# A change to a kernel

A Trainium2 kernel in raw Bass. Each change is traced through the code before it is run; then its result is given, and at the end why.

## The inputs

From the reference program:

~~~python
kernel_name = 'mk_gnn_ffn_d1_gnn_r8_50ce30'
~~~

The reference program's inputs, by name, type and shape:

~~~text
x: float32 [6250, 256]
src: int32 [200000]
dst: int32 [200000]
edge_weight: float32 [200000]
edge_weight_n2: float32 [200000]
L0_gnn_gamma: float32 [256]
L0_gnn_beta: float32 [256]
L0_gnn_W_in: float32 [256, 256]
L0_gnn_b_in: float32 [256]
L0_gnn_W_out: float32 [256, 256]
L0_gnn_b_out: float32 [256]
L0_gnn_W_x2i: float32 [512, 512]
L0_gnn_b_x2i: float32 [512]
L0_gnn_W_h2h: float32 [256, 512]
L0_ffn_attention_mask: float32 [8, 1, 1, 512]
L0_ffn_wr: float32 [256, 1]
L0_ffn_br: float32 [1]
L0_ffn_w1: float32 [256, 1024]
L0_ffn_b1: float32 [1024]
L0_ffn_w2: float32 [1024, 256]
L0_ffn_b2: float32 [256]
~~~

## The kernel

This version passes the check below.

~~~python
import numpy as np
import concourse.bass as bass
from concourse import mybir
from contextlib import ExitStack
P = 128
EPS = 1e-5
def gnn_ffn(nc, x, src, dst, iw, ow, gamma, beta, w_in, b_in, w_out, b_out, w_x2i, b_x2i, w_h2h,
            wr, br, w1, b1, w2, b2, out):
    f32, bf16, i32 = mybir.dt.float32, mybir.dt.bfloat16, mybir.dt.int32
    ALU, ACT, AX = mybir.AluOpType, mybir.ActivationFunctionType, mybir.AxisListType
    NODES, D = x.shape
    EDGES = src.shape[0]
    H = w1.shape[1]
    NB = -(-NODES // P)
    LAST = NODES - (NB - 1) * P
    NPAD = NB * P
    TILES = -(-EDGES // P)
    FULL = EDGES // P
    TAIL = EDGES - FULL * P
    G = 4
    GROUPS = -(-(TILES + NB - 1) // G)
    GROUPS += GROUPS % 2
    EC = -(-(GROUPS * G + G) // P)
    NT = EC * P
    CF, REST = FULL // P, FULL % P
    assert EC == CF + 1 and TILES < NT
    TOPK = max(1, NODES // 2) - 1
    XC = 7
    NX = NB // XC
    assert NX * XC == NB and D == 2 * P
    HC = H // P
    records = nc.dram_tensor("edge_records", [NT, 4 * P], f32, kind="Internal").ap()
    feat_in_table = nc.dram_tensor("feat_in_table", [NPAD, D], f32, kind="Internal").ap()
    a_out_tables = [nc.dram_tensor(f"a_out_table{k}", [NPAD + P, D], f32, kind="Internal").ap() for k in range(G)]
    block_list = nc.dram_tensor("pair_blocks", [NT], i32, kind="Internal").ap()
    with ExitStack() as ctx:
        def sem(name):
            return ctx.enter_context(nc.semaphore(name))
        node_h = ctx.enter_context(nc.sbuf_tensor("node_h", [P, NB, D], f32))
        node_f = ctx.enter_context(nc.sbuf_tensor("node_f", [P, NB, D], f32))
        node_a = ctx.enter_context(nc.sbuf_tensor("node_a", [P, NB, D], f32))
        WORK = 15400
        work = ctx.enter_context(nc.sbuf_tensor("work", [P, WORK], f32))
        banks = [ctx.enter_context(nc.psum_tensor(f"bank{i}", [P, 512], f32)) for i in range(8)]
        class Cut:
            def __init__(self, tensor, words, at=0):
                self.tensor, self.words, self.at = tensor, words, at
            def take(self, n):
                a = self.tensor[:, self.at:self.at + n]
                self.at += n
                assert self.at <= self.words, self.at
                return a
        fixed = Cut(work, WORK)
        ident = fixed.take(P)
        ones = fixed.take(P)
        lower = fixed.take(P)
        number = fixed.take(NT // P)
        spare_row = fixed.take(1)
        col_b = fixed.take(P // 2).bitcast(bf16)
        flags = fixed.take(4)
        WORDS_FIXED = fixed.at
        cut = Cut(work, WORK, WORDS_FIXED)
        pair_src = cut.take(NT)
        pair_iw = cut.take(NT)
        pair_ow = cut.take(NT)
        pair_dloc = cut.take(NT // 2).bitcast(bf16)
        pair_block = cut.take(NT).bitcast(i32)
        ring_at = cut.at
        hot = [cut.take(G * P).rearrange("p (u n) -> p u n", u=G) for _ in range(2)]
        hot_iw = [cut.take(G * P).rearrange("p (u n) -> p u n", u=G) for _ in range(2)]
        same_ow = [cut.take(G * P).rearrange("p (u n) -> p u n", u=G) for _ in range(2)]
        eq = cut.take(G * P).rearrange("p (u n) -> p u n", u=G)
        mix = cut.take(G * P).rearrange("p (u n) -> p u n", u=G)
        rows = [cut.take(D) for _ in range(G)]
        out_rows = [cut.take(G * D) for _ in range(2)]
        gather_idx = [cut.take(G).bitcast(i32) for _ in range(2)]
        scatter_idx = [cut.take(G).bitcast(i32) for _ in range(2)]
        earlier = [cut.take(G) for _ in range(2)]
        spare = cut.take(G)
        pre = Cut(work, WORK, ring_at)
        w_io = pre.take(2 * 2 * D).rearrange("p (k n) -> p k n", k=2)
        b_io = pre.take(2 * D)
        gamma_b = pre.take(D)
        beta_b = pre.take(D)
        mean_b = pre.take(D)
        scale_b = pre.take(D)
        tmp_b = pre.take(D)
        sq = [pre.take(D) for _ in range(2)]
        hT = [pre.take(D).rearrange("p (k n) -> p k n", k=2) for _ in range(2)]
        fi_stage = [pre.take(D) for _ in range(2)]
        assert pre.at <= WORK
        stats = node_a[:, 0:2, :].rearrange("p a b -> p (a b)")[:, 0:NB * 6].rearrange("p (t s) -> p t s", t=NB)
        mv = node_a[:, 2, 0:NB * 2].rearrange("p (t s) -> p t s", t=NB)
        rstd = node_a[:, 3, 0:NB]
        edge = Cut(node_f[:, :, :].rearrange("p t d -> p (t d)"), NB * D)
        src_i = edge.take(NT).bitcast(i32).rearrange("p (c e) -> p c e", e=P)
        dst_i = edge.take(NT).bitcast(i32).rearrange("p (c e) -> p c e", e=P)
        iw_f = edge.take(NT).rearrange("p (c e) -> p c e", e=P)
        ow_f = edge.take(NT).rearrange("p (c e) -> p c e", e=P)
        keys = edge.take(NT)
        diag = edge.take(NT).rearrange("p (c e) -> p c e", e=P)
        junk = edge.take(NT)
        key_i = edge.take(EC).bitcast(i32)
        key_f = edge.take(EC)
        tile_f = edge.take(EC)
        tile_i = edge.take(EC).bitcast(i32)
        blk_f = edge.take(EC)
        blk_i = edge.take(EC).bitcast(i32)
        blk_off = edge.take(EC)
        edge2 = Cut(node_a[:, :, :].rearrange("p t d -> p (t d)"), NB * D, 4 * D)
        rec = edge2.take(EC * 4 * P).rearrange("p (c e f) -> p c e f", c=EC, f=4)
        const_ready = sem("const_ready")
        const_dep = sem("const_dep")
        pads_ready = sem("pads_ready")
        edges_in = sem("edges_in")
        x_in = sem("x_in")
        x_pad = sem("x_pad")
        params_in = sem("params_in")
        rec_int = sem("rec_int")
        rec_flt = sem("rec_flt")
        rec_saved = sem("rec_saved")
        diag_ready = sem("diag_ready")
        keys_row = sem("keys_row")
        dve = sem("dve")
        tiles_known = sem("tiles_known")
        blocks_known = sem("blocks_known")
        block_saved = sem("block_saved")
        block_row = sem("block_row")
        rec_back = sem("rec_back")
        dloc_ready = sem("dloc_ready")
        recT = sem("recT")
        rec_done = sem("rec_done")
        node_a_free = sem("node_a_free")
        node_a_zero = sem("node_a_zero")
        tables_zero = sem("tables_zero")
        var_ready = sem("var_ready")
        std_ready = sem("std_ready")
        xhat_ready = sem("xhat_ready")
        colsum = sem("colsum")
        centered = sem("centered")
        sq_ready = sem("sq_ready")
        sq_used = sem("sq_used")
        cvar_ready = sem("cvar_ready")
        cstd_ready = sem("cstd_ready")
        h_ready = sem("h_ready")
        hT_psum = sem("hT_psum")
        hT_ready = sem("hT_ready")
        feat_psum = sem("feat_psum")
        feat_ready = sem("feat_ready")
        fi_saved = [sem(f"fi_saved{i}") for i in range(2)]
        diag_done = sem("diag_done")
        bcast_done = sem("bcast_done")
        sel_done = sem("sel_done")
        sel_own = sem("sel_own")
        gidx_ready = sem("gidx_ready")
        sidx_ready = sem("sidx_ready")
        idx_own = sem("idx_own")
        issued = sem("issued")
        post_own = sem("post_own")
        mix_psum = sem("mix_psum")
        mix_ready = sem("mix_ready")
        out_psum = sem("out_psum")
        out_ready = sem("out_ready")
        in_psum = sem("in_psum")
        in_added = sem("in_added")
        gathered = [sem(f"gathered{u}") for u in range(G)]
        scattered = [sem(f"scattered{u}") for u in range(G)]
        post = Cut(work, WORK, WORDS_FIXED)
        wx = post.take(4 * 2 * D).rearrange("p (k n) -> p k n", k=4)
        wh = post.take(2 * 2 * D).rearrange("p (k n) -> p k n", k=2)
        w1_s = post.take(2 * H).rearrange("p (k n) -> p k n", k=2)
        w2_s = post.take(HC * D).rearrange("p (k n) -> p k n", k=HC)
        bx_b = post.take(2 * D)
        b2_b = post.take(D)
        wr_b = post.take(D)
        br_b = post.take(1)
        b1_c = post.take(HC)
        w_all = post.take(NB)
        small = post.take(NB * 8).rearrange("p (k t) -> p k t", k=8)
        minus_half = post.take(1)
        st6 = [post.take(6) for _ in range(2)]
        mv2 = [post.take(2) for _ in range(2)]
        rs2 = [post.take(1) for _ in range(2)]
        upper = post.take(P)
        u32s = post.take(8).bitcast(i32)
        cnts = post.take(2)
        acc_t = post.take(G * D).rearrange("p (k d) -> p k d", k=G)
        x_t = post.take(D)
        ao = post.take(D)
        aT = post.take(6 * P).rearrange("p (k n) -> p k n", k=6)
        gates = post.take(2 * D)
        th = post.take(2 * D)
        x1 = post.take(D)
        xn = post.take(D)
        assert post.at <= WORK, post.at
        ffn = Cut(node_h[:, :, :].rearrange("p t d -> p (t d)"), NB * D)
        hid = [ffn.take(HC * 512).rearrange("p (k n) -> p k n", k=HC) for _ in range(2)]
        y_t = [ffn.take(D) for _ in range(2)]
        o_t = [ffn.take(D) for _ in range(2)]
        main_done = sem("main_done")
        post_w = sem("post_w")
        acc_in_s = sem("acc_in_s")
        acc_used = sem("acc_used")
        xr_in = sem("xr_in")
        pool_sum = sem("pool_sum")
        ao_ready = sem("ao_ready")
        trans6 = sem("trans6")
        aT_ready = sem("aT_ready")
        gate_psum = sem("gate_psum")
        gate_in = sem("gate_in")
        gate_out = sem("gate_out")
        var2 = sem("var2")
        rs2_ready = sem("rs2_ready")
        xn_ready = sem("xn_ready")
        xnT_psum = sem("xnT_psum")
        xnT_ready = sem("xnT_ready")
        pconst = sem("pconst")
        pconst_dep = sem("pconst_dep")
        w_done = sem("w_done")
        w_padded = sem("w_padded")
        cnt_ready = sem("cnt_ready")
        tot_ready = sem("tot_ready")
        hid_psum = sem("hid_psum")
        hid_ready = sem("hid_ready")
        y_psum = sem("y_psum")
        y_taken = sem("y_taken")
        o_ready = sem("o_ready")
        o_saved = [sem(f"o_saved{i}") for i in range(2)]
        THRESH_ROUNDS = 32
        FG = -(-NB // 4)
        nblk = [min(4, NB - 4 * g) for g in range(FG)]
        block = ctx.enter_context(nc.Block())
        @block.sync
        def _(sp):
            sp.wait_ge(pads_ready, 4)
            for a, s in ((src, src_i), (dst, dst_i), (iw, iw_f), (ow, ow_f)):
                sp.dma_start(s[:, 0:CF, :], a[0:CF * P * P].rearrange("(c q e) -> q c e", q=P, e=P)).then_inc(edges_in, 16)
                sp.dma_start(s[0:REST, CF, :], a[CF * P * P:FULL * P].rearrange("(q e) -> q e", e=P)).then_inc(edges_in, 16)
                sp.dma_start(s[REST:REST + 1, CF, 0:TAIL], a[FULL * P:EDGES].rearrange("(q e) -> q e", q=1)).then_inc(edges_in, 16)
            sp.wait_ge(x_pad, 1)
            whole = x[0:(NB - 1) * P, :].rearrange("(t p) d -> p t d", p=P)
            for c in range(NX):
                n = min(XC, NB - 1 - c * XC)
                sp.dma_start(node_h[:, c * XC:c * XC + n, :], whole[:, c * XC:c * XC + n, :]).then_inc(x_in, 16)
            sp.dma_start(node_h[0:LAST, NB - 1, :], x[(NB - 1) * P:NODES, :]).then_inc(x_in, 16)
            sp.wait_ge(rec_int, 2)
            sp.wait_ge(rec_flt, 2)
            sp.dma_start(records.rearrange("(c q) f -> q c f", q=P), rec.rearrange("p c e f -> p c (e f)")).then_inc(rec_saved, 16)
            sp.wait_ge(blocks_known, 1)
            with nc.allow_non_contiguous_dma(reason="one word per pair"):
                sp.dma_start(block_list.rearrange("(c q) -> q c", q=P), blk_i).then_inc(block_saved, 16)
            sp.wait_ge(block_saved, 16)
            sp.dma_start(pair_block[0:1, :], block_list.rearrange("(a n) -> a n", a=1)).then_inc(block_row, 16)
            sp.wait_ge(node_a_zero, 1)
            for t in a_out_tables:
                sp.dma_start(t[0:NPAD, :].rearrange("(t p) d -> p t d", p=P), node_a[:, :, :]).then_inc(tables_zero, 16)
                sp.dma_start(t[NPAD:NPAD + P, :], node_a[:, 0, :]).then_inc(tables_zero, 16)
            for t in range(NB):
                sp.wait_ge(feat_ready, t + 1)
                sp.dma_start(feat_in_table[t * P:(t + 1) * P, :], fi_stage[t % 2]).then_inc(fi_saved[t % 2], 16)
            sp.wait_ge(main_done, 3)
            sp.dma_start(wx, w_x2i.rearrange("(k p) n -> p k n", p=P)).then_inc(post_w, 16)
            sp.dma_start(wh, w_h2h.rearrange("(k p) n -> p k n", p=P)).then_inc(post_w, 16)
            sp.dma_start(w1_s, w1.rearrange("(k p) n -> p k n", p=P)).then_inc(post_w, 16)
            sp.dma_start(w2_s, w2.rearrange("(k p) n -> p k n", p=P)).then_inc(post_w, 16)
            sp.dma_start(bx_b, b_x2i.partition_broadcast(P)).then_inc(post_w, 16)
            sp.dma_start(b2_b, b2.partition_broadcast(P)).then_inc(post_w, 16)
            sp.dma_start(wr_b, wr.rearrange("d o -> (o d)").partition_broadcast(P)).then_inc(post_w, 16)
            sp.dma_start(br_b, br.partition_broadcast(P)).then_inc(post_w, 16)
            with nc.allow_non_contiguous_dma(reason="b1 by hidden unit"):
                sp.dma_start(b1_c, b1.rearrange("(k p) -> p k", p=P)).then_inc(post_w, 16)
            for t in range(NB):
                n = P if t < NB - 1 else LAST
                if t:
                    sp.wait_ge(acc_used, 2 * t)
                for k in range(G):
                    sp.dma_start(acc_t[:, k, :], a_out_tables[k][t * P:(t + 1) * P, :]).then_inc(acc_in_s, 16)
                sp.dma_start(x_t[0:n, :], x[t * P:t * P + n, :]).then_inc(xr_in, 16)
            for t in range(NB):
                n = P if t < NB - 1 else LAST
                sp.wait_ge(o_ready, t + 1)
                sp.dma_start(out[t * P:t * P + n, :], o_t[t % 2][0:n, :]).then_inc(o_saved[t % 2], 16)
            sp.wait_ge(o_saved[0], 16 * ((NB + 1) // 2))
            sp.wait_ge(o_saved[1], 16 * (NB // 2))
        @block.gpsimd
        def _(pool):
            pool.memset(src_i[:, CF, :], 0).then_inc(pads_ready, 1)
            pool.memset(dst_i[:, CF, :], NPAD - 1).then_inc(pads_ready, 1)
            pool.memset(iw_f[:, CF, :], 0.0).then_inc(pads_ready, 1)
            pool.memset(ow_f[:, CF, :], 0.0).then_inc(pads_ready, 1)
            pool.memset(node_h[:, NB - 1, :], 0.0).then_inc(x_pad, 1)
            pool.memset(ident, 0.0).then_inc(const_dep, 1)
            pool.memset(lower, 1.0).then_inc(const_dep, 1)
            pool.memset(ones, 1.0).then_inc(const_ready, 1)
            pool.iota(number, pattern=[[P, EC]], base=0, channel_multiplier=1,
                      allow_small_or_imprecise_dtypes=True).then_inc(const_ready, 1)
            pool.iota(spare_row, pattern=[[0, 1]], base=NPAD, channel_multiplier=1,
                      allow_small_or_imprecise_dtypes=True).then_inc(const_ready, 1)
            pool.iota(col_b, pattern=[[1, P]], base=0, channel_multiplier=0,
                      allow_small_or_imprecise_dtypes=True).then_inc(const_ready, 1)
            pool.wait_ge(const_dep, 2)
            pool.affine_select(out=ident, in_=ident, pattern=[[-1, P]], compare_op=ALU.not_equal, fill=1.0,
                               base=0, channel_multiplier=1).then_inc(const_ready, 1)
            pool.affine_select(out=lower, in_=lower, pattern=[[-1, P]], compare_op=ALU.is_gt, fill=0.0,
                               base=0, channel_multiplier=1).then_inc(const_ready, 1)
            pool.wait_ge(tiles_known, 1)
            pool.wait_ge(rec_saved, 16)
            for c in range(EC):
                pool.indirect_dma_start(rec[:, c, :, :].rearrange("p e f -> p (e f)"), None, records,
                                        bass.IndirectOffsetOnAxis(tile_i[:, c:c + 1], 0)).then_inc(rec_back, 16)
            pool.wait_ge(node_a_free, 1)
            pool.memset(node_a[:, :, :], 0.0).then_inc(node_a_zero, 1)
            pool.wait_ge(tables_zero, 32 * G)
            pool.wait_ge(fi_saved[0], 16 * ((NB + 1) // 2))
            pool.wait_ge(fi_saved[1], 16 * (NB // 2))
            def gather(g, h, u, first):
                pool.wait_ge(gidx_ready, g + 1)
                if not first:
                    pool.wait_ge(in_psum, G * (g - 1) + u + 1)
                pool.sem_inc(issued, 1)
                pool.indirect_dma_start(rows[u], None, feat_in_table,
                                        bass.IndirectOffsetOnAxis(gather_idx[h][:, u:u + 1], 0)).then_inc(gathered[u], 16)
            def scatter(g, h, u, first):
                pool.wait_ge(sidx_ready, g + 1)
                pool.wait_ge(out_ready, G * g + u + 1)
                if not first:
                    pool.wait_ge(scattered[u], 16 * g)
                pool.sem_inc(issued, 1)
                pool.indirect_dma_start(a_out_tables[u], bass.IndirectOffsetOnAxis(scatter_idx[h][:, u:u + 1], 0),
                                        out_rows[h][:, u * D:(u + 1) * D], None, compute_op=ALU.add).then_inc(scattered[u], 16)
            def turn_of(g, h, first):
                for u in range(G):
                    gather(g, h, u, False)
                    scatter(g - 1, 1 - h, u, first)
            for u in range(G):
                gather(0, 0, u, True)
            turn_of(1, 1, True)
            with pool.Fori(1, GROUPS // 2) as turn:
                for h in range(2):
                    turn_of(turn * 2 + h, h, False)
            for u in range(G):
                scatter(GROUPS - 1, 1, u, False)
            for u in range(G):
                pool.wait_ge(scattered[u], 16 * GROUPS)
            pool.memset(flags[:, 2:3], 0.0).then_inc(main_done, 1)
            pool.wait_ge(main_done, 3)
            pool.memset(upper, 1.0).then_inc(pconst_dep, 1)
            pool.memset(minus_half, -0.5).then_inc(pconst_dep, 1)
            pool.wait_ge(pconst_dep, 2)
            pool.affine_select(out=upper, in_=upper, pattern=[[1, P]], compare_op=ALU.is_gt, fill=0.0,
                               base=0, channel_multiplier=-1).then_inc(pconst, 1)
            for t in range(NB):
                pool.wait_ge(acc_in_s, 16 * G * (t + 1))
                pool.tensor_tensor(out=acc_t[:, 0, :], in0=acc_t[:, 0, :], in1=acc_t[:, 1, :], op=ALU.add).then_inc(pool_sum, 1)
                pool.tensor_tensor(out=acc_t[:, 2, :], in0=acc_t[:, 2, :], in1=acc_t[:, 3, :], op=ALU.add).then_inc(pool_sum, 1)
                pool.wait_ge(var2, t + 1)
                pool.tensor_tensor(out=rs2[t % 2], in0=mv2[t % 2][:, 1:2], in1=minus_half, op=ALU.pow).then_inc(rs2_ready, 1)
            pool.wait_ge(w_done, 1)
            pool.affine_select(out=w_all, in_=w_all, pattern=[[-P, NB]], compare_op=ALU.is_ge, fill=-3.0e38,
                               base=NODES - 1, channel_multiplier=-1).then_inc(w_padded, 1)
        @block.scalar
        def _(act):
            with nc.allow_non_contiguous_dma(reason="parameters"):
                act.dma_start(w_io[:, :, 0:D], w_in.rearrange("(k p) n -> p k n", p=P)).then_inc(params_in, 16)
                act.dma_start(w_io[:, :, D:2 * D], w_out.rearrange("(k p) n -> p k n", p=P)).then_inc(params_in, 16)
                act.dma_start(b_io[:, 0:D], b_in.partition_broadcast(P)).then_inc(params_in, 16)
                act.dma_start(b_io[:, D:2 * D], b_out.partition_broadcast(P)).then_inc(params_in, 16)
                act.dma_start(gamma_b, gamma.partition_broadcast(P)).then_inc(params_in, 16)
                act.dma_start(beta_b, beta.partition_broadcast(P)).then_inc(params_in, 16)
            act.wait_ge(edges_in, 16 * 12)
            nc.scalar.activation(rec[:, :, :, 2], iw_f, ACT.Copy).then_inc(rec_flt, 1)
            nc.scalar.activation(rec[:, :, :, 3], ow_f, ACT.Copy).then_inc(rec_flt, 1)
            for c in range(EC):
                act.wait_ge(recT, c + 1)
                b = banks[4 + c % 4]
                s = slice(c * P, (c + 1) * P)
                nc.scalar.activation(pair_src[:, s], b[:, 0:P], ACT.Copy)
                nc.scalar.activation(pair_dloc[:, s], b[:, P:2 * P], ACT.Copy)
                nc.scalar.activation(pair_iw[:, s], b[:, 2 * P:3 * P], ACT.Copy)
                nc.scalar.activation(pair_ow[:, s], b[:, 3 * P:4 * P], ACT.Copy).then_inc(rec_done, 1)
            act.wait_ge(var_ready, 1)
            nc.scalar.activation(rstd, rstd, ACT.Sqrt).then_inc(std_ready, 1)
            for t in range(NB):
                act.wait_ge(centered, t // XC + 1)
                if t >= 2:
                    act.wait_ge(sq_used, t - 1)
                nc.scalar.activation(sq[t % 2], node_h[:, t, :], ACT.Square).then_inc(sq_ready, 1)
            act.wait_ge(cvar_ready, 1)
            nc.scalar.activation(tmp_b, tmp_b, ACT.Sqrt).then_inc(cstd_ready, 1)
            for t in range(NB):
                act.wait_ge(hT_psum, t + 1)
                if t >= 2:
                    act.wait_ge(feat_psum, t - 1)
                nc.scalar.activation(hT[t % 2], banks[t % 2][:, 0:D].rearrange("p (k n) -> p k n", k=2),
                                     ACT.Copy).then_inc(hT_ready, 1)
            def group(g, h, first):
                act.wait_ge(mix_psum, g + 1)
                if not first:
                    act.wait_ge(out_psum, G * g)
                nc.scalar.activation(mix, banks[1][:, :].rearrange("p (u n) -> p u n", u=G), ACT.Copy).then_inc(mix_ready, 1)
                for u in range(0, G, 2):
                    act.wait_ge(out_psum, G * g + u + 2)
                    if first is False:
                        act.wait_ge(scattered[u], 16 * (g - 1))
                        act.wait_ge(scattered[u + 1], 16 * (g - 1))
                    nc.scalar.activation(out_rows[h][:, u * D:(u + 2) * D], banks[2 + u // 2][:, :],
                                         ACT.Copy).then_inc(out_ready, 2)
            group(0, 0, True)
            group(1, 1, None)
            with act.Fori(1, GROUPS // 2) as turn:
                for h in range(2):
                    group(turn * 2 + h, h, False)
            for t in range(NB):
                act.wait_ge(trans6, t + 1)
                if t:
                    act.wait_ge(gate_psum, t)
                nc.scalar.activation(aT[:, 0:4, :], banks[0][:, :].rearrange("p (k n) -> p k n", k=4), ACT.Copy)
                nc.scalar.activation(aT[:, 4:6, :], banks[1][:, 0:2 * P].rearrange("p (k n) -> p k n", k=2),
                                     ACT.Copy).then_inc(aT_ready, 1)
                act.wait_ge(gate_in, t + 1)
                nc.scalar.activation(th[:, 0:D], gates[:, 0:D], ACT.Tanh, scale=0.5)
                nc.scalar.activation(th[:, D:2 * D], gates[:, D:2 * D], ACT.Tanh).then_inc(gate_out, 1)
                act.wait_ge(xnT_psum, t + 1)
                nc.scalar.activation(node_a[:, t, :], banks[3][:, 0:D], ACT.Copy).then_inc(xnT_ready, 1)
            k = 0
            for g in range(FG):
                n = nblk[g] * P
                for c in range(HC):
                    act.wait_ge(hid_psum, k + 1)
                    if g >= 2 and c == 0:
                        act.wait_ge(y_psum, 4 * (g - 1))
                    nc.scalar.activation(hid[g % 2][:, c, 0:n], banks[4 + k % 2][:, 0:n], ACT.Gelu_apprx_tanh,
                                         bias=b1_c[:, c:c + 1]).then_inc(hid_ready, 1)
                    k += 1
        @block.vector
        def _(v):
            chain = [0]
            def own(ins):
                chain[0] += 1
                ins.then_inc(dve, 1)
                v.wait_ge(dve, chain[0])
            v.wait_ge(edges_in, 16 * 12)
            nc.vector.tensor_copy(rec[:, :, :, 0], src_i).then_inc(rec_int, 1)
            nc.vector.tensor_copy(rec[:, :, :, 1], dst_i).then_inc(rec_int, 1)
            own(nc.vector.tensor_scalar(key_i, dst_i[:, :, 0], 7, None, ALU.logical_shift_right))
            v.wait_ge(const_ready, 6)
            own(nc.vector.tensor_tensor(key_f, key_i, number, ALU.add))
            own(nc.vector.memset(key_f[0:1, 0:1], 0.0))
            nc.vector.tensor_tensor(diag, ident.unsqueeze(1).to_broadcast([P, EC, P]),
                                    key_f.unsqueeze(2).to_broadcast([P, EC, P]), ALU.mult).then_inc(diag_ready, 1)
            v.wait_ge(keys_row, 1)
            for b in range(4):
                n = min(512, NT - 512 * b)
                ins = nc.vector.tensor_copy(keys[:, 512 * b:512 * b + n], banks[b][:, 0:n])
            own(ins)
            for c in range(EC):
                own(nc.vector.tensor_scalar(junk, keys, number[:, c:c + 1], 0.0, ALU.is_le, ALU.add,
                                            accum_out=tile_f[:, c:c + 1]))
            own(nc.vector.tensor_scalar(tile_f, tile_f, -1.0, None, ALU.add))
            nc.vector.tensor_copy(tile_i, tile_f).then_inc(tiles_known, 1)
            own(nc.vector.tensor_tensor(blk_f, number, tile_f, ALU.subtract))
            nc.vector.tensor_copy(blk_i, blk_f).then_inc(blocks_known, 1)
            own(nc.vector.tensor_scalar(blk_off, blk_f, float(P), None, ALU.mult))
            v.wait_ge(rec_back, 16 * EC)
            nc.vector.tensor_tensor(rec[:, :, :, 1], rec[:, :, :, 1], blk_off.unsqueeze(2).to_broadcast([P, EC, P]),
                                    ALU.subtract).then_inc(dloc_ready, 1)
            v.wait_ge(x_in, 16 * (NX + 1))
            for t in range(NB):
                ins = nc.vector.bn_stats(stats[:, t, :], node_h[:, t, :])
            own(ins)
            for t in range(NB):
                ins = nc.vector.bn_aggr(mv[:, t, :], stats[:, t, :])
            own(ins)
            nc.vector.tensor_scalar(rstd, mv[:, :, 1], EPS, None, ALU.add).then_inc(var_ready, 1)
            v.wait_ge(std_ready, 1)
            own(nc.vector.reciprocal(rstd, rstd))
            for t in range(NB):
                nc.vector.tensor_scalar(node_h[:, t, :], node_h[:, t, :], mv[:, t, 0:1], rstd[:, t:t + 1],
                                        ALU.subtract, ALU.mult).then_inc(xhat_ready, 1)
            v.wait_ge(params_in, 16 * 6)
            v.wait_ge(colsum, 1)
            own(nc.vector.tensor_scalar(mean_b, banks[0][:, 0:D], 1.0 / NODES, None, ALU.mult))
            v.wait_ge(xhat_ready, NB)
            for c in range(NX):
                s = node_h[:, c * XC:(c + 1) * XC, :]
                nc.vector.tensor_tensor(s, s, mean_b.unsqueeze(1).to_broadcast([P, XC, D]),
                                        ALU.subtract).then_inc(centered, 1)
            v.wait_ge(colsum, 2)
            nc.vector.tensor_scalar(tmp_b, banks[1][:, 0:D], 1.0 / NODES, EPS, ALU.mult, ALU.add).then_inc(cvar_ready, 1)
            v.wait_ge(cstd_ready, 1)
            own(nc.vector.reciprocal(scale_b, tmp_b))
            own(nc.vector.tensor_tensor(scale_b, scale_b, gamma_b, ALU.mult))
            v.wait_ge(sq_ready, NB)
            for c in range(NX):
                s = node_h[:, c * XC:(c + 1) * XC, :]
                own(nc.vector.tensor_tensor(s, s, scale_b.unsqueeze(1).to_broadcast([P, XC, D]), ALU.mult))
                nc.vector.tensor_tensor(s, s, beta_b.unsqueeze(1).to_broadcast([P, XC, D]),
                                        ALU.add).then_inc(h_ready, 1)
            v.wait_ge(rec_done, EC)
            nc.vector.memset(flags[:, 0:1], 0.0).then_inc(node_a_free, 1)
            for t in range(NB):
                v.wait_ge(feat_psum, t + 1)
                b = banks[2 + t % 2]
                if t >= 2:
                    v.wait_ge(fi_saved[t % 2], 16 * (t // 2))
                nc.vector.tensor_tensor(node_f[:, t, :], b[:, D:2 * D], b_io[:, D:2 * D], ALU.add)
                nc.vector.tensor_tensor(fi_stage[t % 2], b[:, 0:D], b_io[:, 0:D], ALU.add).then_inc(feat_ready, 1)
            v.wait_ge(fi_saved[0], 16 * ((NB + 1) // 2))
            v.wait_ge(fi_saved[1], 16 * (NB // 2))
            v.wait_ge(node_a_zero, 1)
            def cols(a, g):
                return a[:, bass.ds(g * G, G)]
            def wide(a):
                return a.unsqueeze(2).to_broadcast([P, G, P])
            def rows4(a):
                return a.unsqueeze(1).to_broadcast([P, G, P])
            def spread(g, first):
                if not first:
                    v.wait_ge(sel_own, 4 * g)
                nc.vector.tensor_tensor(eq, rows4(ident), wide(cols(pair_src, g)), ALU.mult).then_inc(diag_done, 1)
            def select(g, h, first):
                if not first:
                    v.wait_ge(in_psum, G * (g - 1))
                nc.vector.tensor_scalar(gather_idx[h], cols(pair_src, g), 0.0, None, ALU.add).then_inc(gidx_ready, 1)
                nc.vector.tensor_tensor(hot[h], rows4(col_b), wide(cols(pair_dloc, g)), ALU.is_equal).then_inc(sel_own, 1)
                v.wait_ge(bcast_done, g + 1)
                nc.vector.tensor_tensor(eq, banks[0][:, :].rearrange("p (u n) -> p u n", u=G), wide(cols(pair_src, g)),
                                        ALU.is_equal).then_inc(sel_own, 1)
                v.wait_ge(sel_own, 4 * g + 2)
                nc.vector.tensor_tensor(hot_iw[h], hot[h], wide(cols(pair_iw, g)), ALU.mult)
                nc.vector.tensor_tensor(same_ow[h], eq, wide(cols(pair_ow, g)), ALU.mult).then_inc(sel_done, 1)
                v.wait_ge(sel_done, g + 1)
                nc.vector.tensor_tensor(eq, eq, rows4(lower), ALU.mult).then_inc(sel_own, 1)
                v.wait_ge(sel_own, 4 * g + 3)
                nc.vector.tensor_reduce(earlier[h], eq, AX.X, ALU.max).then_inc(sel_own, 1)
                v.wait_ge(sel_own, 4 * g + 4)
            def index(g, h, first):
                if first is False:
                    for u in range(G):
                        v.wait_ge(scattered[u], 16 * (g - 1))
                nc.vector.tensor_scalar(spare, earlier[h], spare_row[:, 0:1], None, ALU.mult).then_inc(idx_own, 1)
                v.wait_ge(idx_own, g + 1)
                nc.vector.tensor_tensor(scatter_idx[h], spare, cols(pair_src, g), ALU.max).then_inc(sidx_ready, 1)
            def add(g, blocks):
                for u in range(G):
                    v.wait_ge(in_psum, G * g + u // 2 * 2 + 2)
                    if not (isinstance(g, int) and g == 0 and u == 0):
                        v.wait_ge(in_added, G * g + u)
                    a = node_a[:, bass.ds(blocks[u], 1), :].rearrange("p a d -> p (a d)")
                    nc.vector.tensor_tensor(a, a, banks[4 + u // 2][:, (u % 2) * D:(u % 2 + 1) * D],
                                            ALU.add).then_inc(in_added, 1)
            def load_blocks(g):
                return [v.value_load(pair_block[0:1, bass.ds(g * G + u, 1)], min_val=0, max_val=NB - 1) for u in range(G)]
            def turn_of(g, h, first):
                spread(g + 1, False)
                select(g + 1, 1 - h, first)
                index(g, h, first)
                add(g, load_blocks(g))
            v.wait_ge(rec_done, EC)
            v.wait_ge(block_row, 16)
            spread(0, True)
            select(0, 0, True)
            turn_of(0, 0, True)
            turn_of(1, 1, None)
            with v.Fori(1, GROUPS // 2) as turn:
                for h in range(2):
                    turn_of(turn * 2 + h, h, False)
            nc.vector.memset(flags[:, 1:2], 0.0).then_inc(main_done, 1)
            v.wait_ge(post_w, 16 * 9)
            v.wait_ge(main_done, 3)
            post = [0]
            def link(ins):
                post[0] += 1
                ins.then_inc(post_own, 1)
                v.wait_ge(post_own, post[0])
            for t in range(NB):
                v.wait_ge(pool_sum, 2 * t + 2)
                if t:
                    v.wait_ge(trans6, t)
                nc.vector.tensor_tensor(ao, acc_t[:, 0, :], acc_t[:, 2, :], ALU.add).then_inc(ao_ready, 1)
                v.wait_ge(gate_psum, t + 1)
                nc.vector.tensor_tensor(gates, banks[2][:, :], bx_b, ALU.add).then_inc(gate_in, 1)
                v.wait_ge(gate_out, t + 1)
                new = th[:, D:2 * D]
                link(nc.vector.tensor_tensor(x1, node_h[:, t, :], new, ALU.subtract))
                link(nc.vector.scalar_tensor_tensor(x1, th[:, 0:D], 1.0, x1, ALU.add, ALU.mult))
                link(nc.vector.scalar_tensor_tensor(x1, x1, 0.5, new, ALU.mult, ALU.add))
                v.wait_ge(xr_in, 16 * (t + 1))
                n = P if t < NB - 1 else LAST
                link(nc.vector.tensor_tensor(x1[0:n, :], x1[0:n, :], x_t[0:n, :], ALU.add))
                link(nc.vector.bn_stats(st6[t % 2], x1))
                link(nc.vector.bn_aggr(mv2[t % 2], st6[t % 2]))
                nc.vector.tensor_scalar(mv2[t % 2][:, 1:2], mv2[t % 2][:, 1:2], EPS, None, ALU.add).then_inc(var2, 1)
                v.wait_ge(rs2_ready, t + 1)
                if t:
                    v.wait_ge(xnT_psum, t)
                nc.vector.tensor_scalar(xn, x1, mv2[t % 2][:, 0:1], rs2[t % 2], ALU.subtract, ALU.mult).then_inc(xn_ready, 1)
                v.wait_ge(xn_ready, t + 1)
                link(nc.vector.scalar_tensor_tensor(gates[:, 0:D], xn, 1.0, wr_b, ALU.mult, ALU.mult,
                                                    accum_out=w_all[:, t:t + 1]))
                nc.vector.tensor_tensor(node_f[:, t, :], x1, xn, ALU.add).then_inc(acc_used, 2)
            link(nc.vector.tensor_scalar(w_all, w_all, br_b, None, ALU.add))
            nc.vector.memset(flags[:, 3:4], 0.0).then_inc(w_done, 1)
            v.wait_ge(w_padded, 1)
            cur, cand, msk, bits = (u32s[:, k:k + 1] for k in range(4))
            link(nc.vector.memset(cur, 0))
            for r in range(THRESH_ROUNDS):
                bit = 1 << (31 - r)
                bit = bit - (1 << 32) if r == 0 else bit
                link(nc.vector.tensor_scalar(cand, cur, bit, None, ALU.bitwise_or))
                link(nc.vector.tensor_scalar(msk, cand, 31, None, ALU.arith_shift_right))
                link(nc.vector.tensor_scalar(msk, msk, -1, -(1 << 31), ALU.bitwise_xor, ALU.bitwise_or))
                link(nc.vector.tensor_tensor(bits, cand, msk, ALU.bitwise_xor))
                nc.vector.tensor_scalar(small[:, 0, :], w_all, bits.bitcast(f32), 0.0, ALU.is_ge, ALU.add,
                                        accum_out=cnts[:, 0:1]).then_inc(cnt_ready, 1)
                v.wait_ge(tot_ready, r + 1)
                link(nc.vector.tensor_scalar(msk, banks[6][:, 0:1], float(TOPK), -1.0, ALU.is_ge, ALU.mult))
                link(nc.vector.tensor_scalar(msk, msk, bit, None, ALU.bitwise_and))
                link(nc.vector.tensor_tensor(cur, cur, msk, ALU.bitwise_or))
            link(nc.vector.tensor_scalar(msk, cur, 31, None, ALU.arith_shift_right))
            link(nc.vector.tensor_scalar(msk, msk, -1, -(1 << 31), ALU.bitwise_xor, ALU.bitwise_or))
            link(nc.vector.tensor_tensor(bits, cur, msk, ALU.bitwise_xor))
            thr = bits.bitcast(f32)
            above, equal, incl, rank, pick = (small[:, k, :] for k in range(1, 6))
            link(nc.vector.tensor_scalar(above, w_all, thr, 0.0, ALU.is_gt, ALU.add, accum_out=cnts[:, 0:1]))
            nc.vector.tensor_scalar(equal, w_all, thr, None, ALU.is_equal).then_inc(cnt_ready, 1)
            v.wait_ge(tot_ready, THRESH_ROUNDS + 1)
            link(nc.vector.tensor_copy(pick, banks[6][:, 64:64 + NB]))
            link(nc.vector.memset(small[:, 6, :], 0.0))
            link(nc.vector.tensor_tensor_scan(incl, pick, small[:, 6, :], 0.0, ALU.add, ALU.add))
            link(nc.vector.tensor_tensor(incl, incl, pick, ALU.subtract))
            link(nc.vector.tensor_tensor(rank, incl, banks[6][:, 128:128 + NB], ALU.add))
            link(nc.vector.tensor_scalar(rank, rank, banks[6][:, 0:1], None, ALU.add))
            link(nc.vector.scalar_tensor_tensor(pick, rank, float(TOPK), equal, ALU.is_lt, ALU.mult))
            link(nc.vector.tensor_tensor(pick, pick, above, ALU.add))
            link(nc.vector.tensor_tensor(w_all, w_all, pick, ALU.mult))
            for t in range(NB):
                v.wait_ge(y_psum, t + 1)
                b = banks[2 + t % 2][:, 0:D]
                nc.vector.tensor_tensor(y_t[t % 2], b, b2_b, ALU.add).then_inc(y_taken, 1)
                v.wait_ge(y_taken, t + 1)
                if t >= 2:
                    v.wait_ge(o_saved[t % 2], 16 * (t // 2))
                nc.vector.scalar_tensor_tensor(o_t[t % 2], y_t[t % 2], w_all[:, t:t + 1], node_f[:, t, :],
                                               ALU.mult, ALU.add).then_inc(o_ready, 1)
        @block.tensor
        def _(pe):
            mm, tr = nc.tensor.matmul, nc.tensor.transpose
            pe.wait_ge(const_ready, 6)
            pe.wait_ge(diag_ready, 1)
            flat = diag.rearrange("p c e -> p (c e)")
            for b in range(4):
                n = min(512, NT - 512 * b)
                ins = mm(banks[b][:, 0:n], ones, flat[:, 512 * b:512 * b + n], start=True, stop=True)
            ins.then_inc(keys_row, 1)
            pe.wait_ge(dloc_ready, 1)
            for c in range(EC):
                if c >= 4:
                    pe.wait_ge(rec_done, c - 3)
                for f in range(4):
                    ins = tr(banks[4 + c % 4][:, f * P:(f + 1) * P], rec[:, c, :, f], ident)
                ins.then_inc(recT, 1)
            for t in range(NB):
                n = P if t < NB - 1 else LAST
                pe.wait_ge(xhat_ready, t + 1)
                ins = mm(banks[0][:, 0:D], ones[0:n, :], node_h[0:n, t, :], start=t == 0, stop=t == NB - 1)
            ins.then_inc(colsum, 1)
            for t in range(NB):
                n = P if t < NB - 1 else LAST
                pe.wait_ge(sq_ready, t + 1)
                ins = mm(banks[1][:, 0:D], ones[0:n, :], sq[t % 2][0:n, :], start=t == 0, stop=t == NB - 1)
                ins.then_inc(sq_used, 1)
            pe.wait_ge(sq_used, NB)
            pe.nop().then_inc(colsum, 1)
            pe.wait_ge(params_in, 16 * 6)
            pe.wait_ge(cvar_ready, 1)
            for t in range(NB):
                pe.wait_ge(h_ready, t // XC + 1)
                if t >= 2:
                    pe.wait_ge(hT_ready, t - 1)
                tr(banks[t % 2][:, 0:P], node_h[:, t, 0:P], ident)
                tr(banks[t % 2][:, P:2 * P], node_h[:, t, P:2 * P], ident).then_inc(hT_psum, 1)
                pe.wait_ge(hT_ready, t + 1)
                if t >= 2:
                    pe.wait_ge(feat_ready, t - 1)
                mm(banks[2 + t % 2][:, :], hT[t % 2][:, 0, :], w_io[:, 0, :], start=True, stop=False)
                mm(banks[2 + t % 2][:, :], hT[t % 2][:, 1, :], w_io[:, 1, :], start=False, stop=True).then_inc(feat_psum, 1)
            pe.wait_ge(feat_ready, NB)
            pe.wait_ge(block_row, 16)
            def src_rows(g):
                pe.wait_ge(diag_done, g + 1)
                mm(banks[0][:, :], ones, eq.rearrange("p u n -> p (u n)"), start=True, stop=True).then_inc(bcast_done, 1)
            def group(g, h, first, more=True):
                blocks = [pe.value_load(pair_block[0:1, bass.ds(g * G + u, 1)], min_val=0, max_val=NB - 1) for u in range(G)]
                pe.wait_ge(sel_done, g + 1)
                if not first:
                    pe.wait_ge(mix_ready, g)
                for u in range(G):
                    ins = mm(banks[1][:, u * P:(u + 1) * P], hot[h][:, u, :], same_ow[h][:, u, :], start=True, stop=True)
                ins.then_inc(mix_psum, 1)
                src_rows(g + 1)
                pe.wait_ge(mix_ready, g + 1)
                for u in range(G):
                    if not first and u % 2 == 0:
                        pe.wait_ge(out_ready, G * (g - 1) + u + 2)
                    f = node_f[:, bass.ds(blocks[u], 1), :].rearrange("p a d -> p (a d)")
                    mm(banks[2 + u // 2][:, (u % 2) * D:(u % 2 + 1) * D], mix[:, u, :], f,
                       start=True, stop=True).then_inc(out_psum, 1)
                for u in range(G):
                    pe.wait_ge(gathered[u], 16 * (g + 1))
                    if not first and u % 2 == 0:
                        pe.wait_ge(in_added, G * (g - 1) + u + 2)
                    mm(banks[4 + u // 2][:, (u % 2) * D:(u % 2 + 1) * D], hot_iw[h][:, u, :], rows[u],
                       start=True, stop=True).then_inc(in_psum, 1)
            src_rows(0)
            group(0, 0, True)
            group(1, 1, False)
            with pe.Fori(1, GROUPS // 2) as turn:
                for h in range(2):
                    group(turn * 2 + h, h, False)
            pe.wait_ge(in_psum, G * GROUPS)
            pe.nop().then_inc(main_done, 1)
            pe.wait_ge(main_done, 3)
            pe.wait_ge(post_w, 16 * 9)
            for t in range(NB):
                if t:
                    pe.wait_ge(aT_ready, t)
                for k in range(2):
                    tr(banks[0][:, k * P:(k + 1) * P], node_a[:, t, k * P:(k + 1) * P], ident)
                    tr(banks[1][:, k * P:(k + 1) * P], node_h[:, t, k * P:(k + 1) * P], ident)
                pe.wait_ge(ao_ready, t + 1)
                for k in range(2):
                    ins = tr(banks[0][:, (2 + k) * P:(3 + k) * P], ao[:, k * P:(k + 1) * P], ident)
                ins.then_inc(trans6, 1)
                pe.wait_ge(aT_ready, t + 1)
                if t:
                    pe.wait_ge(gate_in, t)
                for k in range(6):
                    ins = mm(banks[2][:, :], aT[:, k, :], wx[:, k, :] if k < 4 else wh[:, k - 4, :],
                             start=k == 0, stop=k == 5)
                ins.then_inc(gate_psum, 1)
                pe.wait_ge(xn_ready, t + 1)
                if t:
                    pe.wait_ge(xnT_ready, t)
                for k in range(2):
                    ins = tr(banks[3][:, k * P:(k + 1) * P], xn[:, k * P:(k + 1) * P], ident)
                ins.then_inc(xnT_psum, 1)
            for r in range(THRESH_ROUNDS):
                pe.wait_ge(cnt_ready, r + 1)
                mm(banks[6][:, 0:1], ones, cnts[:, 0:1], start=True, stop=True).then_inc(tot_ready, 1)
            pe.wait_ge(cnt_ready, THRESH_ROUNDS + 1)
            pe.wait_ge(pconst, 1)
            mm(banks[6][:, 0:1], ones, cnts[:, 0:1], start=True, stop=True)
            mm(banks[6][:, 64:64 + NB], ones, small[:, 2, :], start=True, stop=True)
            mm(banks[6][:, 128:128 + NB], upper, small[:, 2, :], start=True, stop=True).then_inc(tot_ready, 1)
            pe.wait_ge(xnT_ready, NB)
            k = 0
            y = 0
            for g in range(FG):
                n = nblk[g]
                for c in range(HC):
                    if k >= 2:
                        pe.wait_ge(hid_ready, k - 1)
                    for kk in range(2):
                        ins = mm(banks[4 + k % 2][:, 0:n * P], w1_s[:, kk, c * P:(c + 1) * P],
                                 node_a[:, 4 * g:4 * g + n, kk * P:(kk + 1) * P], start=kk == 0, stop=kk == 1)
                    ins.then_inc(hid_psum, 1)
                    k += 1
                pe.wait_ge(hid_ready, k)
                for b in range(n):
                    if y >= 2:
                        pe.wait_ge(y_taken, y - 1)
                    for c in range(HC):
                        ins = mm(banks[2 + y % 2][:, 0:D], hid[g % 2][:, c, b * P:(b + 1) * P],
                                 w2_s[:, c, :], start=c == 0, stop=c == HC - 1)
                    ins.then_inc(y_psum, 1)
                    y += 1
def kernel(x, src, dst, edge_weight, edge_weight_n2, L0_gnn_gamma, L0_gnn_beta, L0_gnn_W_in, L0_gnn_b_in,
           L0_gnn_W_out, L0_gnn_b_out, L0_gnn_W_x2i, L0_gnn_b_x2i, L0_gnn_W_h2h, L0_ffn_attention_mask,
           L0_ffn_wr, L0_ffn_br, L0_ffn_w1, L0_ffn_b1, L0_ffn_w2, L0_ffn_b2):
    import concourse.bacc as bacc
    from concourse.bass_utils import run_bass_kernel_spmd
    nc = bacc.Bacc("TRN2", target_bir_lowering=False, num_devices=1)
    given = dict(x=x, src=src, dst=dst, iw=edge_weight, ow=edge_weight_n2, gamma=L0_gnn_gamma, beta=L0_gnn_beta,
                 w_in=L0_gnn_W_in, b_in=L0_gnn_b_in, w_out=L0_gnn_W_out, b_out=L0_gnn_b_out, w_x2i=L0_gnn_W_x2i,
                 b_x2i=L0_gnn_b_x2i, w_h2h=L0_gnn_W_h2h, wr=L0_ffn_wr, br=L0_ffn_br, w1=L0_ffn_w1, b1=L0_ffn_b1,
                 w2=L0_ffn_w2, b2=L0_ffn_b2)
    arrays, args = {}, []
    for name, a in given.items():
        a = np.ascontiguousarray(a)
        arrays[f"{name}_dram"] = a
        args.append(nc.dram_tensor(f"{name}_dram", a.shape, mybir.dt.from_np(a.dtype), kind="ExternalInput").ap())
    args.append(nc.dram_tensor("out_dram", x.shape, mybir.dt.float32, kind="ExternalOutput").ap())
    gnn_ffn(nc, *args)
    return run_bass_kernel_spmd(nc, [arrays], core_ids=[0]).results[0]["out_dram"]
~~~

## The check

Each version is built for the chip and then run in the instruction-level simulator with its race detector on. The run must end, and the outputs must be finite and agree with the reference within bounds. A version can fail by a data race, a semaphore race, a deadlock, NaN or inf, wrong values, a read of memory that it has not written, or a refusal by the build. The simulator fills memory that was never written with NaN and refuses most reads of bytes that still belong to an earlier tile. The race detector takes semaphore waits and drains, with what follows from them, as order. Queue order serves between TensorE's matmuls and transposes, except in the row-tile case below; on another engine it does not order a compute instruction's write after an earlier compute instruction's read, whatever the distance. It also counts as data races, when nothing orders them, two engines on one PSUM bank and 32-partition quadrant, reads included; two matmuls from different row tiles of one tiling mode into one bank and quadrant; and two Pool instructions in which different Q7 cores both read or both write the same 16 partitions, the cores being counted from each operand's start partition. A wait on an engine's compute instruction covers its earlier compute instructions. Most reads of SBUF or PSUM bytes last written under another tensor's name are refused, padding included.

## Change 1, to the kernel above

~~~diff
--- before.py
+++ after.py
@@ -66,12 +66,12 @@
         pair_dloc = cut.take(NT // 2).bitcast(bf16)
         pair_block = cut.take(NT).bitcast(i32)
         ring_at = cut.at
-        hot = [cut.take(G * P).rearrange("p (u n) -> p u n", u=G) for _ in range(2)]
+        hot = cut.take(G * P).rearrange("p (u n) -> p u n", u=G)
         hot_iw = [cut.take(G * P).rearrange("p (u n) -> p u n", u=G) for _ in range(2)]
-        same_ow = [cut.take(G * P).rearrange("p (u n) -> p u n", u=G) for _ in range(2)]
+        same_ow = cut.take(G * P).rearrange("p (u n) -> p u n", u=G)
         eq = cut.take(G * P).rearrange("p (u n) -> p u n", u=G)
         mix = cut.take(G * P).rearrange("p (u n) -> p u n", u=G)
-        rows = [cut.take(D) for _ in range(G)]
+        rows = [[cut.take(D) for _ in range(G)] for _ in range(2)]
         out_rows = [cut.take(G * D) for _ in range(2)]
         gather_idx = [cut.take(G).bitcast(i32) for _ in range(2)]
         scatter_idx = [cut.take(G).bitcast(i32) for _ in range(2)]
@@ -316,9 +316,9 @@
             def gather(g, h, u, first):
                 pool.wait_ge(gidx_ready, g + 1)
                 if not first:
-                    pool.wait_ge(in_psum, G * (g - 1) + u + 1)
+                    pool.wait_ge(in_psum, G * (g - 2) + u + 1)
                 pool.sem_inc(issued, 1)
-                pool.indirect_dma_start(rows[u], None, feat_in_table,
+                pool.indirect_dma_start(rows[h][u], None, feat_in_table,
                                         bass.IndirectOffsetOnAxis(gather_idx[h][:, u:u + 1], 0)).then_inc(gathered[u], 16)
             def scatter(g, h, u, first):
                 pool.wait_ge(sidx_ready, g + 1)
@@ -328,16 +328,16 @@
                 pool.sem_inc(issued, 1)
                 pool.indirect_dma_start(a_out_tables[u], bass.IndirectOffsetOnAxis(scatter_idx[h][:, u:u + 1], 0),
                                         out_rows[h][:, u * D:(u + 1) * D], None, compute_op=ALU.add).then_inc(scattered[u], 16)
-            def turn_of(g, h, first):
+            def turn_of(g, h, first_gather, first_scatter):
                 for u in range(G):
-                    gather(g, h, u, False)
-                    scatter(g - 1, 1 - h, u, first)
+                    gather(g, h, u, first_gather)
+                    scatter(g - 1, 1 - h, u, first_scatter)
             for u in range(G):
                 gather(0, 0, u, True)
-            turn_of(1, 1, True)
+            turn_of(1, 1, True, True)
             with pool.Fori(1, GROUPS // 2) as turn:
                 for h in range(2):
-                    turn_of(turn * 2 + h, h, False)
+                    turn_of(turn * 2 + h, h, False, False)
             for u in range(G):
                 scatter(GROUPS - 1, 1, u, False)
             for u in range(G):
@@ -522,13 +522,15 @@
                 if not first:
                     v.wait_ge(in_psum, G * (g - 1))
                 nc.vector.tensor_scalar(gather_idx[h], cols(pair_src, g), 0.0, None, ALU.add).then_inc(gidx_ready, 1)
-                nc.vector.tensor_tensor(hot[h], rows4(col_b), wide(cols(pair_dloc, g)), ALU.is_equal).then_inc(sel_own, 1)
+                if not (isinstance(g, int) and g == 0):
+                    v.wait_ge(mix_psum, g)
+                nc.vector.tensor_tensor(hot, rows4(col_b), wide(cols(pair_dloc, g)), ALU.is_equal).then_inc(sel_own, 1)
                 v.wait_ge(bcast_done, g + 1)
                 nc.vector.tensor_tensor(eq, banks[0][:, :].rearrange("p (u n) -> p u n", u=G), wide(cols(pair_src, g)),
                                         ALU.is_equal).then_inc(sel_own, 1)
                 v.wait_ge(sel_own, 4 * g + 2)
-                nc.vector.tensor_tensor(hot_iw[h], hot[h], wide(cols(pair_iw, g)), ALU.mult)
-                nc.vector.tensor_tensor(same_ow[h], eq, wide(cols(pair_ow, g)), ALU.mult).then_inc(sel_done, 1)
+                nc.vector.tensor_tensor(hot_iw[h], hot, wide(cols(pair_iw, g)), ALU.mult)
+                nc.vector.tensor_tensor(same_ow, eq, wide(cols(pair_ow, g)), ALU.mult).then_inc(sel_done, 1)
                 v.wait_ge(sel_done, g + 1)
                 nc.vector.tensor_tensor(eq, eq, rows4(lower), ALU.mult).then_inc(sel_own, 1)
                 v.wait_ge(sel_own, 4 * g + 3)
@@ -696,7 +698,7 @@
                 if not first:
                     pe.wait_ge(mix_ready, g)
                 for u in range(G):
-                    ins = mm(banks[1][:, u * P:(u + 1) * P], hot[h][:, u, :], same_ow[h][:, u, :], start=True, stop=True)
+                    ins = mm(banks[1][:, u * P:(u + 1) * P], hot[:, u, :], same_ow[:, u, :], start=True, stop=True)
                 ins.then_inc(mix_psum, 1)
                 src_rows(g + 1)
                 pe.wait_ge(mix_ready, g + 1)
@@ -710,7 +712,7 @@
                     pe.wait_ge(gathered[u], 16 * (g + 1))
                     if not first and u % 2 == 0:
                         pe.wait_ge(in_added, G * (g - 1) + u + 2)
-                    mm(banks[4 + u // 2][:, (u % 2) * D:(u % 2 + 1) * D], hot_iw[h][:, u, :], rows[u],
+                    mm(banks[4 + u // 2][:, (u % 2) * D:(u % 2 + 1) * D], hot_iw[h][:, u, :], rows[h][u],
                        start=True, stop=True).then_inc(in_psum, 1)
             src_rows(0)
             group(0, 0, True)
~~~

### Trace

1. Hunks in order.
- Allocation: `hot` and `same_ow` become single 512-word buffers, and `rows` becomes two sets of four 256-word buffers.
- `gather`: the wait goes from `in_psum` at G*(g-1)+u+1 to G*(g-2)+u+1. The target becomes `rows[h][u]`, and the semaphore `gathered[u]` stays.
- Pool `turn_of`: separate first flags for gather and scatter; the g = 1 gather now has no `in_psum` wait.
- `select`: a new `v.wait_ge(mix_psum, g)` for g above 0; `hot` and `same_ow` lose their index.
- PE `group`: the mix matmul reads the single buffers, and the in matmul reads `rows[h][u]`.

2. Space. `hot` gives back 512 words, `same_ow` gives back 512, and `rows` takes 1024. The net is zero, so `out_rows` and everything after it keep their offsets and the bound of 15400 is met as before.

3. Do the shifted ring offsets meet live `pre` data? From `ring_at`: hot 0-512, hot_iw 512-1536, same_ow 1536-2048, eq 2048-2560, mix 2560-3072, rows[0] 3072-4096, rows[1] 4096-5120. The `pre` side is w_io 0-1024, b_io 1024-1536, gamma/beta 1536-2048, mean/scale 2048-2560, tmp 2560-2816, sq 2816-3328, hT 3328-3840, fi_stage 3840-4352.
- hot and hot_iw[0] lie over w_io. PE's last read carries `feat_psum`, which DVE waits for.
- hot_iw[1] lies over b_io. DVE's last reads are covered by `feat_ready`, then SP's DMA, then the DVE waits on both `fi_saved`.
- eq lies over mean_b and scale_b. The mean_b read increments `centered`, which ACT waits for before `sq_ready`, which DVE waits for; the scale_b read goes through `own`.
- same_ow lies over gamma and beta. gamma's read is in `own`; beta's is followed by `h_ready`, PE, `feat_psum` and DVE.
- mix lies over tmp_b and sq[0]. Both finish long before `mix_psum` can rise.
- rows[0][0] lies over sq[1], rows[0][1] and [2] over hT, rows[0][3] over fi_stage[0], rows[1][0] over fi_stage[1]. Pool waits for both `fi_saved` totals before any gather, which follows all feat matmuls.
All of it belongs to the one tensor `work`, so no name changes.

4. Can the single `hot` be overwritten while it is read? select(1) writes `hot` after `mix_psum` >= 1, which PE's last mix matmul of group 0 raises. The DVE read into `hot_iw[0]` precedes the instruction carrying `sel_done`, and `v.wait_ge(sel_done, 1)` covers it. `same_ow` is written later in the same select, behind the same `mix_psum` wait. At g = 5, `mix_psum` >= 5 means groups 0 to 4 are done. These single buffers are ordered.

5. `hot_iw[h]` at g = 2: `v.wait_ge(in_psum, G * (g - 1))` is 4, so group 0's in matmuls are done. At g = 1 slot 1 is fresh. `gather_idx[h]` stands behind the same wait: group 0's in matmuls themselves followed `gathered[u]`.

6. Could the new `mix_psum` wait close a cycle? In turn_of(g-1), DVE waits for PE's mix of group g-1. PE needs `sel_done` g, given in select(g-1), and `mix_ready` g-1, given by ACT after PE's earlier group. PE finishing group g-2 needs `in_added` from add(g-3), already issued by DVE, and `gathered` of g-2, which Pool issued after `gidx_ready`. PE's `src_rows(g)` needs `diag_done` g+1; spread(g) comes before select(g). ACT's copies for g-2 wait for scatters of older groups, which Pool issues before gather(g). No cycle.

7. Is `rows[h][u]` itself overwritten early? gather(2) writes rows[0][u] after `in_psum` >= u+1, the matmul that read gather 0's rows. gather(3) waits for 4+u+1, the group 1 matmul. Even the last one, g = GROUPS-1, waits for group g-2. The write-after-read order is right, provided that PE's read came after the correct DMA.

8. So what does `pe.wait_ge(gathered[u], 16 * (g + 1))` now prove? Formerly gather(g) waited for the in matmul of group g-1, which itself waited for `gathered[u]` >= 16*g, so only one gather was ever in flight on `gathered[u]`. Now Pool issues gather(0,0,u) for four u. Then turn_of(1,1,True,True) issues gather(1,1,0) after only `gidx_ready` >= 2. That comes from select(1), and select(1, first=True) has no `in_psum` wait. Nothing before it waits for `gathered[0]`.

9. Is there an indirect order? select(1)'s `gidx_ready` follows select(0) and spread(1), which hang on `bcast_done` 1, `sel_done` and `sel_own`; PE raises `bcast_done` 1 in `src_rows(0)`, before any `gathered` wait. For u = 1, Pool has additionally passed scatter(0,·,0), which needs `out_ready` >= 1. ACT raises that from `out_psum`, and PE's out matmuls also precede the `gathered` waits in `group`. No path passes completion of gather(0,0,u).

10. Middle trip, g = 6. gather(6) waits for `in_psum` >= 16+u+1, group 4, and `gidx_ready` >= 7, whose DVE wait is `in_psum` >= 20, groups 0 to 4. Scatter(4) before it needs group 4's outputs, and scatter(5,0) needs group 5's out matmuls, not its in matmuls. Gather 5 is proven complete by PE's in matmul of group 5, for which gather(6) does not wait. So gathers 5 and 6 are both allowed in flight, incrementing the same `gathered[u]`, while PE waits for 96.

11. Does the shared queue help? The Trainium skill's DMA page says that engines finish independently and two DMAs in flight on one semaphore let early increments of the later one satisfy the wait for the earlier; it asks for one semaphore per slot in flight. With gathers 0 and 1 in flight, `gathered[0]` >= 16 can be met by some of each. Pool issue order is no completion order. The passing code keeps one at a time here, as scatter does with `pool.wait_ge(scattered[u], 16 * g)`.

12. Remaining places: scatter is unaltered except for its flag, with True for g-1 = 0 and False in the loop, as before. The end waits and `main_done` are unaltered; PE's final `gathered` counts reach 16*GROUPS, covering rows[1] before `post` reuses the bytes.

13. Weighing. Layout, single buffers and progress hold. The fault is in `gathered[u]`: the wait for 16*(g+1) can be met by increments of gather g+1 while gather g is unfinished. A semaphore race is the forecast. The resulting unordered read of `rows[h][u]` could be reported as a data race instead, but it is a consequence of the ambiguous wait. Values may well come out right in a simulator that finishes the DMAs in order.

Verdict before the run: it fails with a semaphore race (chance of passing: 8 in 100).

### Result

The version failed with a semaphore race.

~~~text
SemaphoreRace: PE (I-6089) waits for semaphore $155 gathered0 >= 16, which can be met by Pool (I-659) (incremented it to 16) and also by Pool (I-679) (incremented it to 32): on hardware the wait may pass after either.
~~~

## Trying a fix

Steps 8 to 11 found this. PE's wait for `gathered0` >= 16 is group 0's; Pool's I-659 (to 16) and I-679 (to 32) are likely gathers 0 and 1. The repair gives each row set its own semaphores, for every u.

~~~diff
--- before.py
+++ after.py
@@ -164,5 +164,5 @@
         in_psum = sem("in_psum")
         in_added = sem("in_added")
-        gathered = [sem(f"gathered{u}") for u in range(G)]
+        gathered = [[sem(f"gathered{h}_{u}") for u in range(G)] for h in range(2)]
         scattered = [sem(f"scattered{u}") for u in range(G)]
         post = Cut(work, WORK, WORDS_FIXED)
@@ -320,5 +320,5 @@
                 pool.sem_inc(issued, 1)
                 pool.indirect_dma_start(rows[h][u], None, feat_in_table,
-                                        bass.IndirectOffsetOnAxis(gather_idx[h][:, u:u + 1], 0)).then_inc(gathered[u], 16)
+                                        bass.IndirectOffsetOnAxis(gather_idx[h][:, u:u + 1], 0)).then_inc(gathered[h][u], 16)
             def scatter(g, h, u, first):
                 pool.wait_ge(sidx_ready, g + 1)
@@ -710,5 +710,5 @@
                        start=True, stop=True).then_inc(out_psum, 1)
                 for u in range(G):
-                    pe.wait_ge(gathered[u], 16 * (g + 1))
+                    pe.wait_ge(gathered[h][u], 8 * (g - h + 2))
                     if not first and u % 2 == 0:
                         pe.wait_ge(in_added, G * (g - 1) + u + 2)
~~~

Groups 0 and 1 wait for 16, groups 2 and 3 for 32, each on its own set. Gather g+2 reuses a semaphore only after group g's in matmul, which followed the wait for gather g, so one DMA is in flight per semaphore. Four more semaphores stay within the 256 on the core, of which some are reserved, and no SBUF word is added. The remaining risks are the expression `g - h` inside the loop and a fault hidden behind the first; both look small. Chance of passing: 90 in 100.

The patched version passed the check.

The pass confirms separate semaphores per row set, and that the count `8 * (g - h + 2)` builds inside the loop; the patched version was not run on a chip. The patch cures the fault: each `gathered[h][u]` has one gather in flight. It adds no wait and keeps both row sets and the early gather, at the price of four more semaphores. That the two Pool increments are gathers 0 and 1 follows from the code: only the gathers increment `gathered[0]`, each by 16, and Pool issues them in program order.

## Why change 1 failed

The deciding rule is in the Trainium skill's DMA page: engines finish independently, so two DMAs in flight on one semaphore can fill the count early. Before the change, the wait for `in_psum` at `G * (g - 1) + u + 1` held each gather until the matmul using the previous one was done, so one was in flight per semaphore.

On a chip, PE could read stale rows; this was not run.

The trace in hindsight. The forecast was right, by the right cause. Steps 8 to 11 decided it and hold: no path leads from gather 0's completion to the issue of gather 1, and both can fill a count of 16. The result settles the doubt of step 13 over which report comes first. The patched version changes only the gather semaphores and their count, so its pass supports the closed steps 2 to 7 on space, single buffers and progress in the simulator. Step 5 takes the end of gather 0, and with it the reuse of `gather_idx[h]`, from PE's wait on `gathered[u]`. In change 1 that wait did not prove it, so this part of step 5 needs the proviso that step 7 states; it holds with the patch.

To carry over. When a change loosens the wait that held back a DMA's next issue, check every wait on its semaphore that does not count the new increment. The increment is safe if it is ordered after that wait, or after the increments that the wait counts. If neither holds, restore such an order or give each slot in flight its own semaphore, with the wait count recomputed.
